# A change to a kernel

A Trainium2 kernel in raw Bass. Each change is traced through the code before it is run; then its result is given, and at the end why.

## The inputs

From the reference program:

~~~python
kernel_name = 'mk_early_fusion_d1_tok_img512_r4_25bf9b'
~~~

The reference program's inputs, by name, type and shape:

~~~text
x: float32 [64, 3, 224, 224]
txt: float32 [64, 32, 128]
L0_tok_conv_w: float32 [768, 128]
L0_tok_conv_b: float32 [128]
L0_tok_cls_token: float32 [1, 1, 128]
L0_tok_pos_embed: float32 [1, 197, 128]
L0_tok_ln1_w: float32 [4, 128]
L0_tok_ln1_b: float32 [4, 128]
L0_tok_qkv_w: float32 [4, 128, 384]
L0_tok_qkv_b: float32 [4, 384]
L0_tok_proj_w: float32 [4, 128, 128]
L0_tok_proj_b: float32 [4, 128]
L0_tok_ln2_w: float32 [4, 128]
L0_tok_ln2_b: float32 [4, 128]
L0_tok_fc1_w: float32 [4, 128, 256]
L0_tok_fc1_b: float32 [4, 256]
L0_tok_fc2_w: float32 [4, 256, 128]
L0_tok_fc2_b: float32 [4, 128]
L0_tok_norm_w: float32 [128]
L0_tok_norm_b: float32 [128]
L0_attn_ln_g: float32 [128]
L0_attn_ln_b: float32 [128]
L0_attn_W_proj: float32 [128, 256]
L0_attn_conv_w: float32 [128, 1, 4]
L0_attn_conv_b: float32 [128]
L0_attn_W_x: float32 [128, 64]
L0_attn_W_dt: float32 [32, 128]
L0_attn_b_dt: float32 [128]
L0_attn_A_log: float32 [128, 16]
L0_attn_D: float32 [128]
L0_ffn_W1: float32 [128, 128]
L0_ffn_b1: float32 [128]
L0_ffn_W2: float32 [128, 128]
L0_ffn_b2: float32 [128]
~~~

## The kernel

This version passes the check below. Parts that the changes do not touch are left out, as marked.

~~~python
from contextlib import ExitStack
import concourse.bass as bass
from concourse import mybir
F32 = mybir.dt.float32
BF16 = mybir.dt.bfloat16
ACT = mybir.ActivationFunctionType
ALU = mybir.AluOpType
AX = mybir.AxisListType
P = 128
ARENA = 33500
CREDIT = 3
def shift(u, d):
    q, par, lq = u
    n = par + d
    return (q + n // 2, n % 2, lq + n // 2)
def V(u, k=1, j=0):
    q, par = u[:2]
    return q * (2 * k) + ((par + CREDIT) * k + j + 1)
def VD(u, n):
    return u[0] * (16 * n) + 16 * n
def early_fusion(nc, x, txt, conv_w, conv_b, cls_token, pos_embed, ln1_w, ln1_b, qkv_w, qkv_b,
                 proj_w, proj_b, ln2_w, ln2_b, fc1_w, fc1_b, fc2_w, fc2_b, norm_w, norm_b,
                 m_ln_g, m_ln_b, m_W_proj, m_conv_w, m_conv_b, m_W_x, m_W_dt, m_b_dt, m_A_log, m_D,
                 f_W1, f_b1, f_W2, f_b2, out, scratch, debug=None):
    B, CH, IMG, _ = x.shape
    D = conv_w.shape[1]
    DEPTH = ln1_w.shape[0]
    NT = pos_embed.shape[1]
    PS = 16
    G = IMG // PS
    NP = G * G
    HEADS, HD = 8, D // 8
# ... lines 33 to 35 left out
    PAIRS = UNITS // 2
    TXT = txt.shape[1]
    S = NT + TXT
# ... lines 39 to 43 left out
    KT = (P, NT - P)
    SCALE = HD ** -0.5
    with ExitStack() as ctx:
# ... lines 47 to 49 left out
        def sem(name):
            if name not in sems:
                sems[name] = ctx.enter_context(nc.semaphore(name))
            return sems[name]
        def passed(eng):
            eng.sem_inc(sem("s_passed"), 1)
# ... lines 56 to 94 left out
        s_const = sem("s_const")
        s_init = sem("s_init")
        s_wl = sem("s_wl")
        s_xl = [sem("s_xl0"), sem("s_xl1")]
        s_posT = sem("s_posT")
        s_pose = sem("s_pose")
        s_emb = sem("s_emb")
        s_hemb = sem("s_hemb")
        NXL = 2 * 2 * CH
        with nc.Block() as block:
# ... lines 105 to 120 left out
            def _(sp):
                for half in range(2):
                    for c in range(CH):
                        r = (half * CH + c) * PS
                        src = conv_w.rearrange("(c i f j) n -> f c i j n", c=CH, i=PS, f=2)[half, c]
                        sp.dma_start(wconv[r:r + PS], src).then_inc(s_wl, 16)
# ... lines 127 to 130 left out
                def load(u):
                    q, par = u
                    for half in range(2):
                        for c in range(CH):
                            for b in range(2):
                                r = (half * CH + c) * PS
                                src = x[bass.ds(q * 4 + (par * 2 + b), 1), c].rearrange(
                                    "b (g i) w -> i (b g) w", i=PS)[:, :, 8 * half:]
                                dst = patches[r:r + PS, par, b].rearrange(
                                    "p (g w) -> p g w", w=IMG)[:, :, 0:IMG - 8 * half]
                                sp.dma_start(dst, src).then_inc(s_xl[par], 16)
                load((0, 0))
                load((0, 1))
                with sp.Fori(1, PAIRS) as q:
                    for par in range(2):
                        sp.wait_ge(s_emb, q * 2 + (par - 1))
                        passed(sp)
                        load((q, par))
            @block.tensor
            def _(pe):
# ... lines 151 to 154 left out
                with pe.Fori(0, PAIRS) as q:
                    for par in range(2):
                        pe.wait_ge(s_xl[par], VD((q, par), NXL))
# ... lines 158 to 164 left out
            def _(dve):
# ... lines 166 to 170 left out
                with dve.Fori(0, PAIRS) as q:
                    for par in range(2):
                        dve.wait_ge(s_emb, q * 2 + (par + 1))
                        dst = h[:, bass.ds(q * (2 * T2) + par * T2, T2)].rearrange("p (b n) -> p b n", n=NT)
                        dve.tensor_tensor(dst[:, :, 1:NT],
# ... lines 176 to 178 left out
        if debug == "embed":
            s_dbg = sem("s_dbg")
# ... lines 181 to 187 left out
        stack = carve(2, 2, HEADS * T2, dt=BF16)
        vaug = carve(2, 2 * 2 * HEADS * 2 * HD)
# ... lines 190 to 195 left out
        mparts = carve(2, 2, 32, dt=BF16)
        mrows = carve(2, NT + 1, dt=BF16)
        sq, rs, y = carve(T2), carve(T2), carve(T2)
        qk32 = carve(2, T2)
        res32 = carve(2, T2)
        parts = carve(3, 2, T2, dt=BF16)
        act = carve(2, T2)
        wqkv_raw = carve(3 * D)
        wqk_perm = carve(2, D)
        bqkv_row = carve(3 * D)
        bqk_perm = carve(2, D)
        wq_f, wk_f, wv_f = carve(D), carve(D), carve(D)
        wproj_pad = carve(2, D)
        wproj_raw = carve(D)
        wfc1_raw = carve(2 * D)
        wfc1_f = carve(2 * D)
        wfc2 = carve(2, D)
        vecs = carve(8)
        bias = carve(8)
        msel = carve(HG, P, dt=BF16)
        L1W, L1B, L2W, L2B, PB, F2B, F1B = 0, 1, 2, 3, 4, 5, 6
        QB, KB, VB, HB, OB = 0, 1, 2, 3, 5
        Q_TERMS = (0, 0, 0, 1, 1, 2)
        K_TERMS = (0, 1, 2, 0, 1, 0)
        NLD = 2 * len(Q_TERMS)
        KROWS = HD * len(Q_TERMS)
        NWL = 4 + 1 + 1 + 1 + 1 + 1 + 1 + 6 + 2
        vau = [vaug[:, p_, :].rearrange("p (b t h c) -> p b t h c", b=2, t=2, h=HEADS) for p_ in range(2)]
        for n_ in ("p_centered p_squared p_vared p_logged p_rstd p_normed p_qk_mm p_v_mm p_qk_out p_v_out "
                   "p_hi p_res p_mid p_lo t_projected t_added t_centered t_squared t_vared t_logged t_rstd "
                   "t_normed t_fc1 t_gelu t_fc2 t_done").split():
            sem(n_)
        for n_ in "a_scores a_max a_hi a_res a_mid a_lo a_mT a_mrows a_keys a_exp a_pv a_sums a_logsum a_rsum a_out".split():
            sem(n_)
        STEPS = 4
        PER = {"a_scores": 8, "a_max": 8, "a_keys": 8, "a_exp": 8}
        W = {n_: PER.get(n_, STEPS) if n_[:2] == "a_" else 1 for n_ in sems if n_[:2] in ("p_", "t_", "a_")}
        def credit(eng, names):
            for n_ in names.split():
# ... lines 235 to 241 stand in the diff
        s_bmm = sem("s_bmm")
        s_bias = sem("s_bias")
        s_zero = sem("s_zero")
        s_ones = sem("s_ones")
        s_sel = sem("s_sel")
        FOLDS, BMMS, BIASES = 8, 2, 4
# ... lines 248 to 284 stand in the diff
                    rnd((base + it, 1, it), prep=True, tail=True)
# ... lines 286 to 291 stand in the diff
        with nc.Block() as block:
            @block.sync
            def _(sp):
                def fold(L):
                    sp.wait_ge(s_zero, 5)
                    done(sp, "t_done", (L * PAIRS - 1, 1, 0))
                    pw = proj_w[bass.ds(L, 1)].rearrange("a (g i d) n -> (a i) d g n", g=2, i=HG)
                    for i in range(HG):
                        sp.dma_start(wproj_pad[32 * i:32 * i + HD], pw[i]).then_inc(s_wld, 16)
                    sp.dma_start(wqkv_raw, qkv_w[bass.ds(L, 1)].rearrange("a k n -> (a k) n")).then_inc(s_wld, 16)
                    sp.dma_start(bqkv_row[0:1], qkv_b[bass.ds(L, 1)]).then_inc(s_wld, 16)
                    sp.dma_start(wproj_raw, proj_w[bass.ds(L, 1)].rearrange("a k n -> (a k) n")).then_inc(s_wld, 16)
                    sp.dma_start(wfc1_raw, fc1_w[bass.ds(L, 1)].rearrange("a k n -> (a k) n")).then_inc(s_wld, 16)
                    f2 = fc2_w[bass.ds(L, 1)].rearrange("a (c k) n -> (a c) k n", c=2)
                    for c in range(2):
                        sp.dma_start(wfc2[:, c, :], f2[c]).then_inc(s_wld, 16)
                    for col, v in ((L1W, ln1_w), (L1B, ln1_b), (L2W, ln2_w), (L2B, ln2_b), (PB, proj_b), (F2B, fc2_b)):
                        sp.dma_start(vecs[:, col:col + 1], v[bass.ds(L, 1)].rearrange("a d -> d a")).then_inc(s_wld, 16)
                    f1b = fc1_b[bass.ds(L, 1)].rearrange("a (c d) -> c d a", c=2)
                    for c in range(2):
                        sp.dma_start(vecs[:, F1B + c:F1B + c + 1], f1b[c]).then_inc(s_wld, 16)
# ... lines 313 to 329 stand in the diff
                def rnd(u, prep, tail):
                    if prep:
                        move(shift(u, 1))
                layers(sp, fold, rnd, chain_only)
                sp.wait_ge(s_stacked[0], VD((DEPTH * PAIRS - 1, 0, 0), NLD))
                sp.wait_ge(s_stacked[1], VD((DEPTH * PAIRS - 1, 1, 0), NLD))
            @block.gpsimd
            def _(pool):
                credit(pool, "p_hi p_res p_mid p_lo")
                pool.memset(vaug, 1.0).then_inc(s_ones, 1)
                pool.memset(msel, 0.0).then_inc(s_sel, 1)
                pool.wait_ge(s_sel, 1)
                for part in range(3):
                    pool.affine_select(out=msel, in_=msel, compare_op=ALU.not_equal, fill=1.0,
                                       base=-HG * part, pattern=[[-1, HG], [0, P]],
                                       channel_multiplier=1).then_inc(s_sel, 1)
                    pool.wait_ge(s_sel, part + 2)
                def split(u):
# ... lines 348 to 354 stand in the diff
                    pool.tensor_tensor(res32, qk32, parts[:, 0], ALU.subtract).then_inc(sems["p_res"], 1)
                    done(pool, "p_res", u)
                    passed(pool)
                    pool.tensor_scalar(parts[:, 1], res32, 1.0, 0.0, ALU.mult, ALU.add).then_inc(sems["p_mid"], 1)
                    done(pool, "p_mid", u)
                    pool.tensor_tensor(parts[:, 2], res32, parts[:, 1], ALU.subtract).then_inc(sems["p_lo"], 1)
                def chain_only(u, what):
                    if what == "prep":
                        split(u)
                def rnd(u, prep, tail):
                    if prep:
                        split(shift(u, 1))
                layers(pool, lambda L: None, rnd, chain_only)
            @block.tensor
            def _(pe):
                credit(pe, "p_centered p_vared p_qk_mm p_v_mm t_projected t_centered t_vared t_fc1 t_fc2 "
                           "a_scores a_mT a_keys a_pv")
                pe.wait_ge(s_sel, 4)
                pe.wait_ge(s_ones, 1)
                pe.wait_ge(s_zero, 5)
                def fold(L):
                    pe.wait_ge(s_fold, L * FOLDS + FOLDS)
                    for col, w, b, ln in ((QB, wqk_perm[:, 0], bqk_perm[:, 0], L1B), (KB, wqk_perm[:, 1], bqk_perm[:, 1], L1B),
                                          (VB, wqkv_raw[:, 2 * D:3 * D], bqkv_row[:, 2 * D:3 * D], L1B),
                                          (HB, wfc1_raw[:, 0:D], None, L2B), (HB + 1, wfc1_raw[:, D:2 * D], None, L2B)):
                        last = pe.matmul(ps[:, 5, col:col + 1], w, vecs[:, ln:ln + 1], start=True, stop=b is None)
                        if b is not None:
                            last = pe.matmul(ps[:, 5, col:col + 1], b, e0[:, :], start=False, stop=True)
                    last.then_inc(s_bmm, 1)
                    pe.wait_ge(s_bias, L * BIASES + 3)
                    pe.matmul(ps[:, 6, 0:1], wproj_raw, bias[:, VB:VB + 1], start=True, stop=True).then_inc(s_bmm, 1)
                def chain(name, u, after):
                    par = u[1]
                    if name == "p_center":
                        done(pe, "t_done", shift(u, -3))
                        done(pe, "p_qk_out", shift(u, -1))
                        done(pe, "p_v_out", shift(u, -1))
                        if after is not None:
                            done(pe, "t_done", after)
# ... lines 394 to 408 left out
                    elif name == "t_proj":
# ... lines 410 to 412 left out
                        done(pe, "a_out", u, STEPS - 1)
# ... lines 414 to 432 left out
                def attend(name, u, i, t):
                    par = u[1]
                    b, g = divmod(i, 2)
                    ap = i % 2
                    qs = stack[0:KROWS, par, 0, :].rearrange("p (h n) -> p h n", h=HEADS)
                    ks = stack[0:KROWS, par, 1, :].rearrange("p (h n) -> p h n", h=HEADS)
                    if name == "scores":
                        if i == 0 and t == 0:
                            pe.wait_ge(s_stacked[par], VD(u, NLD))
                        done(pe, "a_max", u, 2 * i + t - 1)
                        for hh in range(HG):
                            last = pe.matmul(ps[0:KT[t], hh // 2, (hh % 2) * NT:(hh % 2 + 1) * NT],
                                             qs[:, HG * g + hh, b * NT + t * P:b * NT + t * P + KT[t]],
                                             ks[:, HG * g + hh, b * NT:(b + 1) * NT], start=True, stop=True)
                        last.then_inc(sems["a_scores"], 1)
                    elif name == "mrow":
                        done(pe, "a_lo", u, i)
                        done(pe, "a_mrows", u, i - 1)
                        for tt in range(2):
                            last = pe.matmul(ps[0:32, 7, tt * P:tt * P + KT[tt]], mparts[0:KT[tt], ap, tt, :],
                                             identb[0:KT[tt], 0:KT[tt]], start=True, stop=True)
                        last.then_inc(sems["a_mT"], 1)
                    elif name == "keys":
                        if t == 0:
                            done(pe, "a_mrows", u, i)
                        done(pe, "a_exp", u, 2 * i + t - 1)
                        for hh in range(HG):
                            o = ps[0:KT[t], 2 + hh // 2, (hh % 2) * NT:(hh % 2 + 1) * NT]
                            pe.matmul(o, ks[:, HG * g + hh, b * NT + t * P:b * NT + t * P + KT[t]],
                                      qs[:, HG * g + hh, b * NT:(b + 1) * NT], start=True, stop=False)
                            last = pe.matmul(o, msel[:, hh, 0:KT[t]], mrows[:, ap, 0:NT], start=False, stop=True)
                        last.then_inc(sems["a_keys"], 1)
                    elif name == "values":
                        done(pe, "a_exp", u, 2 * i + 1)
                        done(pe, "a_out", u, i - 1)
                        for t_ in range(2):
                            for hh in range(HG):
                                last = pe.matmul(ps[32 * hh:32 * hh + 32, 4, 0:NT], vau[par][0:KT[t_], b, t_, HG * g + hh, :],
                                                 probs[0:KT[t_], ap, t_, hh, :], start=(t_ == 0), stop=(t_ == 1))
                        last.then_inc(sems["a_pv"], 1)
# ... lines 473 to 487 stand in the diff
                           "a_exp a_logsum a_rsum")
                def fold(L):
                    exp_ln_tables()
                    sc.wait_ge(s_bias, L * BIASES + BIASES)
                def exp_ln_tables():
                    sc.preload_act_table_set("natural_log_exp_and_others")
                def rstd(pre, u):
                    done(sc, pre + "_vared", u)
                    sc.activation(rs, ps[:, 6, 0:T2], ACT.Ln, bias=eps_col[:, :]).then_inc(sems[pre + "_logged"], 1)
                    done(sc, pre + "_logged", u)
                    sc.activation(rs, rs, ACT.Exp, scale=-0.5).then_inc(sems[pre + "_rstd"], 1)
                def chain(name, u):
                    if name == "p_center" or name == "t_center":
                        pre = name[0]
                        done(sc, pre + "_centered", u)
                        sc.activation(sq, ps[:, 5, 0:T2], ACT.Square).then_inc(sems[pre + "_squared"], 1)
                    elif name == "p_var" or name == "t_var":
                        rstd(name[0], u)
                    elif name == "p_qk":
                        done(sc, "p_qk_mm", u)
                        done(sc, "p_lo", shift(u, -1))
                        sc.activation(qk32[:, 0, :], ps[:, 5, 0:T2], ACT.Identity, bias=bias[:, QB:QB + 1], scale=SCALE)
                        sc.activation(qk32[:, 1, :], ps[:, 6, 0:T2], ACT.Identity, bias=bias[:, KB:KB + 1]).then_inc(sems["p_qk_out"], 1)
                    elif name == "t_fc1":
                        done(sc, "t_fc1", u)
                        sc.activation(act[:, 0, :], ps[:, 5, 0:T2], ACT.Gelu, bias=bias[:, HB:HB + 1])
                        sc.activation(act[:, 1, :], ps[:, 6, 0:T2], ACT.Gelu, bias=bias[:, HB + 1:HB + 2]).then_inc(sems["t_gelu"], 1)
                        exp_ln_tables()
                def attend(name, u, i, t):
                    ap = i % 2
                    if name == "keys":
                        done(sc, "a_keys", u, 2 * i + t)
                        done(sc, "a_pv", u, i - 2)
                        sc.activation(probs[0:KT[t], ap, t].rearrange("p (a b) n -> p a (b n)", a=2),
                                      ps[0:KT[t], 2:4, 0:2 * NT], ACT.Exp).then_inc(sems["a_exp"], 1)
                    elif name == "values":
                        done(sc, "a_sums", u, i)
                        done(sc, "a_out", u, i - 2)
                        sc.activation(rsum[:, ap], sums[:, ap], ACT.Ln).then_inc(sems["a_logsum"], 1)
                        done(sc, "a_logsum", u, i)
                        sc.activation(rsum[:, ap], rsum[:, ap], ACT.Exp, scale=-1.0).then_inc(sems["a_rsum"], 1)
# ... lines 529 to 543 stand in the diff
                for z in (negmax, mparts, mrows):
                    dve.memset(z, 0.0).then_inc(s_zero, 1)
                dve.memset(wproj_pad, 0.0).then_inc(s_zero, 1)
                dve.memset(bqkv_row, 0.0).then_inc(s_zero, 1)
                def fold(L):
                    dve.wait_ge(s_wld, L * (16 * NWL) + 16 * NWL)
                    for s_ in range(2):
                        dve.tensor_copy(wqk_perm[:, s_].rearrange("p (d h) -> p d h", h=HEADS),
                                        wqkv_raw[:, s_ * D:(s_ + 1) * D].rearrange("p (h d) -> p d h", h=HEADS)).then_inc(s_fold, 1)
                        dve.tensor_copy(bqk_perm[:, s_].rearrange("p (d h) -> p d h", h=HEADS),
                                        bqkv_row[:, s_ * D:(s_ + 1) * D].rearrange("p (h d) -> p d h", h=HEADS)).then_inc(s_fold, 1)
                    dve.wait_ge(s_fold, L * FOLDS + 4)
                    for dst, src, ln in ((wq_f, wqk_perm[:, 0], L1W), (wk_f, wqk_perm[:, 1], L1W),
                                         (wv_f, wqkv_raw[:, 2 * D:3 * D], L1W), (wfc1_f, wfc1_raw, L2W)):
                        dve.tensor_scalar(dst, src, vecs[:, ln:ln + 1], None, ALU.mult).then_inc(s_fold, 1)
                    dve.wait_ge(s_bmm, L * BMMS + 1)
                    dve.tensor_scalar(bias[:, QB:QB + 1], ps[:, 5, QB:QB + 1], SCALE, None, ALU.mult).then_inc(s_bias, 1)
                    dve.tensor_copy(bias[:, KB:VB + 1], ps[:, 5, KB:VB + 1]).then_inc(s_bias, 1)
                    dve.tensor_tensor(bias[:, HB:HB + 2], ps[:, 5, HB:HB + 2], vecs[:, F1B:F1B + 2], ALU.add).then_inc(s_bias, 1)
                    dve.wait_ge(s_bmm, L * BMMS + 2)
                    dve.tensor_tensor(bias[:, OB:OB + 1], ps[:, 6, 0:1], vecs[:, PB:PB + 1], ALU.add).then_inc(s_bias, 1)
                    dve.wait_ge(s_bias, L * BIASES + BIASES)
                def chain(name, u):
                    par = u[1]
                    if name == "p_var" or name == "t_var":
                        pre = name[0]
                        done(dve, pre + "_rstd", u)
                        dve.tensor_tensor(y, ps[:, 5, 0:T2], rs, ALU.mult).then_inc(sems[pre + "_normed"], 1)
                    elif name == "p_v":
                        done(dve, "p_v_mm", u)
                        done(dve, "a_pv", shift(u, -2), STEPS - 1)
                        for t in range(2):
                            src = ps[0:KT[t], 5, :].rearrange("p (b t h c) -> p b t h c", b=2, t=2, h=HEADS)[:, :, t]
                            for b in range(2):
                                last = dve.tensor_copy(vau[par][0:KT[t], b, t, :, 0:HD], src[:, b])
                        last.then_inc(sems["p_v_out"], 1)
                    elif name == "t_proj":
                        done(dve, "t_projected", u)
                        dve.scalar_tensor_tensor(hu(u), ps[:, 5, 0:T2], bias[:, OB:OB + 1], hu(u), ALU.add, ALU.add).then_inc(sems["t_added"], 1)
                    elif name == "t_fc2":
                        done(dve, "t_fc2", u)
                        dve.scalar_tensor_tensor(hu(u), ps[:, 5, 0:T2], vecs[:, F2B:F2B + 1], hu(u), ALU.add, ALU.add).then_inc(sems["t_done"], 1)
                def attend(name, u, i, t):
                    par = u[1]
                    b, g = divmod(i, 2)
                    ap = i % 2
                    mp = mparts[:, ap]
                    if name == "scores":
                        done(dve, "a_scores", u, 2 * i + t)
                        dve.tensor_reduce(negmax[0:KT[t], ap, t], ps[0:KT[t], 0:2, 0:2 * NT].rearrange(
                            "p a (b n) -> p a b n", b=2), AX.X, ALU.max, negate=True).then_inc(sems["a_max"], 1)
                    elif name == "max":
                        done(dve, "a_max", u, 2 * i + 1)
                        done(dve, "a_mT", u, i - 2)
                        dve.tensor_copy(mp[:, :, 0:HG], negmax[:, ap]).then_inc(sems["a_hi"], 1)
                        done(dve, "a_hi", u, i)
                        dve.tensor_tensor(negres[:, ap], negmax[:, ap], mp[:, :, 0:HG], ALU.subtract).then_inc(sems["a_res"], 1)
                        done(dve, "a_res", u, i)
                        dve.tensor_copy(mp[:, :, HG:2 * HG], negres[:, ap]).then_inc(sems["a_mid"], 1)
                        done(dve, "a_mid", u, i)
                        dve.tensor_tensor(mp[:, :, 2 * HG:3 * HG], negres[:, ap], mp[:, :, HG:2 * HG], ALU.subtract).then_inc(sems["a_lo"], 1)
                    elif name == "mrow":
                        done(dve, "a_mT", u, i)
                        done(dve, "a_keys", u, 2 * (i - 2) + 1)
                        dve.tensor_copy(mrows[0:32, ap, 0:NT], ps[0:32, 7, 0:NT]).then_inc(sems["a_mrows"], 1)
                    elif name == "values":
                        done(dve, "a_pv", u, i)
                        done(dve, "a_logsum", u, i - 2)
                        passed(dve)
                        dve.stream_shuffle(sums[:, ap], ps[:, 4, 0:NT], [HD + k % HD for k in range(32)]).then_inc(sems["a_sums"], 1)
                        done(dve, "a_rsum", u, i)
                        done(dve, "t_projected", shift(u, -2))
                        dve.tensor_tensor(onorm[:, par, g, b * NT:(b + 1) * NT], ps[:, 4, 0:NT], rsum[:, ap], ALU.mult).then_inc(sems["a_out"], 1)
# ... lines 617 to 631 stand in the diff
                @block.sync
                def _(sp):
                    sp.dma_start(out, h[:, :]).then_inc(s_dbg, 16)
                    sp.wait_ge(s_dbg, 16)
            return
        at[0] = 0
        txt_rows = carve(2, D)
        hc, skip, yn, zz = carve(S2), carve(S2), carve(S2), carve(S2)
        sq3, rs3 = carve(S2), carve(S2)
        PADW = TAPS - 1
        xpad = carve(2, S + 2 * PADW)
        cv = carve(2, S2)
        ex, op, lg = carve(2 * S2), carve(2 * S2), carve(2 * S2)
        lz = carve(S2)
        dbc = carve(2, S2)
        bres = carve(2, S2)
        uu = carve(2, 2, S2)
        delta = carve(2, 2, S2)
        du = carve(2, 2, S2)
        bcs = carve(2, 2, S2, dt=BF16)
        zg = carve(2, S2)
        res = carve(2, S2)
        decay = carve(2, 2, S2)
        brep = carve(2, 2, S2)
        inp = carve(2, 2, S2)
        state = carve(2, 2, S2)
        prod = carve(2, 2, S2)
        h1, gl, fo = carve(S2), carve(S2), carve(S2)
        rows = carve(2 * 2, D)
        wp_raw, wp_f = carve(2 * D), carve(2 * D)
        wx_pad = carve(D)
        wdt_pad = carve(D)
        w1_raw, w2_raw, w1T, w2T = carve(D), carve(D), carve(D), carve(D)
        diagD = carve(D)
        amat = carve(NS)
        alog = carve(NS)
        mvec = carve(16)
        taps = carve(TAPS)
        bxz = carve(2)
        bsel = carve(2 * NS, P, dt=BF16)
        NW, NB, LG, LB, CB, DTB, DV, B1, B2 = range(9)
        for n_ in ("n_centered n_squared n_vared n_logged n_rstd n_scaled n_normed n_txt n_txt_out "
# ... lines 674 to 679 left out
            sem(n_)
            W[n_] = 2 * TAPS if n_ == "conv_step" else 1
        for n_ in "m_b m_brep m_inp m_c m_decay m_scan m_prod m_sum".split():
            sem(n_)
            W[n_] = NS
        s_txt = [sem("s_txt0"), sem("s_txt1")]
        s_stored = [sem("s_stored0"), sem("s_stored1")]
        s_w3, s_set, s_set2, s_mm3, s_ev3, s_neg = (sem(n_) for n_ in "s_w3 s_set s_set2 s_mm3 s_ev3 s_neg".split())
        PRE = ("n_center", "n_var", "txt", "k_center", "k_var", "g_center", "g_var", "xz", "conv", "z1", "su1", "z2",
               "su2", "z3", "su3", "dbc", "split", "dt", "sd1", "sd2", "sd3", "du")
        POST = ("gate", "f_center", "f_var", "f_1", "f_2", "f_T")
        def ticks3(pre, post):
            chain = (list(POST) if post else []) + (list(PRE) if pre else [])
            yield "start", 0
            for n in range(NS):
                yield "ahead", n + 1
                yield "step", n
                for c in chain[:2]:
                    yield c, 0
                chain = chain[2:]
            assert not chain
        def fusion(eng, rnd, chain_only, at_block=lambda: None):
            first, last = (0, 0, 0), (PAIRS - 1, 1, PAIRS - 1)
            chain_only(first, "pre")
            rnd(first, pre=True, post=False)
            with eng.Fori(0, PAIRS - 1) as it:
                at_block()
                rnd((it, 1, it), pre=True, post=True)
                rnd((it + 1, 0, it + 1), pre=True, post=True)
            at_block()
            rnd(last, pre=False, post=True)
            chain_only(last, "post")
# ... lines 712 to 715 left out
        with nc.Block() as block:
            @block.sync
            def _(sp):
                sp.wait_ge(s_set, 7)
                def put(dst, src):
                    sp.dma_start(dst, src).then_inc(s_w3, 16)
# ... lines 722 to 733 left out
                def load_txt(u):
                    q, par = u[:2]
                    done(sp, "n_txt", shift(u, -2))
                    src = txt[bass.ds(q * 4 + 2 * par, 2)].rearrange("b n d -> (b n) d")
                    sp.dma_start(txt_rows[0:2 * TXT, par, :], src).then_inc(s_txt[par], 16)
# ... lines 739 to 745 left out
                def chain_only(u, what):
# ... lines 747 to 750 left out
                def rnd(u, pre, post):
# ... lines 752 to 755 left out
                fusion(sp, rnd, chain_only)
                for par in range(2):
                    sp.wait_ge(s_stored[par], VD((PAIRS - 1, par, 0), 2))
            @block.gpsimd
            def _(pool):
# ... lines 761 to 773 left out
                def chain(name, u):
                    par = u[1]
                    if name in ("su1", "sd1"):
                        pre = name[:2]
                        done(pool, pre + "_exp", u)
                        passed(pool)
# ... lines 780 to 785 left out
                    elif name == "split":
# ... lines 787 to 789 left out
                        passed(pool)
# ... lines 791 to 794 left out
                        passed(pool)
# ... lines 796 to 799 left out
                        passed(pool)
# ... lines 801 to 810 left out
                def chain_only(u, what):
                    for name in (PRE if what == "pre" else POST):
                        chain(name, u)
                def rnd(u, pre, post):
                    for name, n in ticks3(pre, post):
                        if name == "start":
                            inputs(u, 0)
                        elif name == "ahead" and n < NS:
                            inputs(u, n)
                        elif name in PRE:
                            chain(name, shift(u, 1))
                fusion(pool, rnd, chain_only)
            @block.tensor
            def _(pe):
# ... lines 825 to 834 left out
                def center_of(src, pre):
                    pe.matmul(ps[:, 6, 0:src.shape[-1]], center[:, :], src, start=True, stop=True).then_inc(sems[pre + "_centered"], 1)
# ... lines 837 to 839 left out
                def chain(name, u, after=None):
# ... lines 841 to 847 left out
                    elif name == "txt":
                        pe.wait_ge(s_txt[par], VD(u, 1))
# ... lines 850 to 921 left out
                def chain_only(u, what):
                    for name in (PRE if what == "pre" else POST):
                        chain(name, u, u)
                def rnd(u, pre, post):
                    for name, n in ticks3(pre, post):
# ... lines 927 to 929 left out
                        elif name == "ahead":
# ... lines 931 to 936 left out
                        elif name in PRE:
                            chain(name, shift(u, 1))
                        else:
                            chain(name, shift(u, -1), u)
                fusion(pe, rnd, chain_only)
            @block.scalar
            def _(sc):
# ... lines 944 to 946 left out
                def exp_ln_tables():
                    sc.preload_act_table_set("natural_log_exp_and_others")
                exp_ln_tables()
# ... lines 950 to 966 left out
                def exp_neg_abs(dst, src, pre, u):
                    sc.activation(dst, src, ACT.Abs).then_inc(sems[pre + "_abs"], 1)
                    done(sc, pre + "_abs", u)
                    sc.activation(dst, dst, ACT.Exp, scale=-1.0).then_inc(sems[pre + "_exp"], 1)
                def chain(name, u):
# ... lines 972 to 1008 left out
                    elif name == "f_1":
                        done(sc, "f_mm1", u)
                        sc.activation(gl, ps[:, 6, 0:S2], ACT.Gelu, bias=mvec[:, B1:B1 + 1]).then_inc(sems["f_gelu"], 1)
                        exp_ln_tables()
                    elif name == "f_T":
                        done(sc, "f_T", u)
                        pu = shift(u, -1)
                        sc.wait_ge(s_stored[pu[1]], VD(pu, 2))
# ... lines 1017 to 1032 left out
                def chain_only(u, what):
                    for name in (PRE if what == "pre" else POST):
                        chain(name, u)
                def rnd(u, pre, post):
                    for name, n in ticks3(pre, post):
                        if name == "start" or (name == "ahead" and n < NS):
                            rep_b(u, n)
                            decays(u, n)
                        elif name in PRE:
                            chain(name, shift(u, 1))
                        elif name in POST:
                            chain(name, shift(u, -1))
                fusion(sc, rnd, chain_only, exp_ln_tables)
            @block.vector
            def _(dve):
# ... lines 1048 to 1056 left out
                def conv(u):
# ... lines 1058 to 1060 left out
                    for k in range(TAPS):
                        for v, off in ((vf, k), (vb, 2 * PADW - k)):
                            src = xpad[:, :, off:off + S]
                            if k == 0:
                                dve.tensor_scalar(v, src, taps[:, 0:1], mvec[:, CB:CB + 1], ALU.mult, ALU.add).then_inc(sems["conv_step"], 1)
                            else:
                                done(dve, "conv_step", u, j - 2)
                                dve.scalar_tensor_tensor(v, src, taps[:, k:k + 1], v, ALU.mult, ALU.add).then_inc(sems["conv_step"], 1)
                            j += 1
                def chain(name, u):
# ... lines 1071 to 1104 left out
                    elif name in ("su3", "sd3"):
                        pre = name[:2]
                        done(dve, pre + "_cor", u)
                        if pre == "su":
                            done(dve, "m_sum", shift(u, -2), 0)
                            dst = uu[:, par]
                        else:
                            done(dve, "m_decay", shift(u, -2), NS - 1)
                            dst = delta[:, par]
                        dve.scalar_tensor_tensor(flat(dst), flat(cv), 0.0, lg, ALU.max, ALU.add).then_inc(sems[pre + "_out"], 1)
# ... lines 1115 to 1131 left out
                def chain_only(u, what):
                    for name in (PRE if what == "pre" else POST):
                        chain(name, u)
                def rnd(u, pre, post):
                    for name, n in ticks3(pre, post):
                        if name == "step":
                            step(u, n)
                        elif name in PRE:
                            chain(name, shift(u, 1))
                        elif name in POST:
                            chain(name, shift(u, -1))
                fusion(dve, rnd, chain_only)
# ... lines 1144 to 1149 left out
def kernel(**inputs):
    import numpy as _np
    import concourse.bacc as _bacc
    from concourse.bass_utils import run_bass_kernel_spmd as _run
# ... lines 1154 to 1161 left out
    scratch = nc.dram_tensor("scratch", (2, 3, 2, dim, 2 * tokens), BF16, kind="Internal").ap()
    early_fusion(nc, *args, out, scratch)
    r = _run(nc, [arrays], core_ids=[0])
    return r.results[0]["out_0"]
~~~

## The check

Each version is built for the chip and then run in the instruction-level simulator with its race detector on. The run must end, and the outputs must be finite and agree with the reference within bounds. A version can fail by a data race, a semaphore race, a deadlock, NaN or inf, wrong values, a read of memory that it has not written, or a refusal by the build. The simulator fills memory that was never written with NaN and refuses most reads of bytes that still belong to an earlier tile.

## Change 1, to the kernel above

~~~diff
--- before.py
+++ after.py
@@ -235,7 +235,6 @@
                 eng.sem_inc(sems[n_], CREDIT * W[n_])
         def done(eng, name, u, j=0):
             eng.wait_ge(sems[name], V(u, W[name], j))
-        s_parted = [sem("s_parted0"), sem("s_parted1")]
         s_stacked = [sem("s_stacked0"), sem("s_stacked1")]
         s_wld = sem("s_wld")
         s_fold = sem("s_fold")
@@ -248,37 +247,40 @@
         def ticks(prep, tail):
             chain = (["p_center", "p_var", "p_qk", "p_v"] if prep else []) + (
                 ["t_proj", "t_center", "t_var", "t_fc1", "t_fc2"] if tail else [])
-            yield "scores", 0, 0
-            yield "scores", 0, 1
-            yield "max", 0, 0
-            yield "mrow", 0, 0
+            def link():
+                if chain:
+                    yield chain.pop(0), 0, 0, 0
             for i in range(STEPS):
-                if i + 1 < STEPS:
-                    yield "scores", i + 1, 0
-                yield "keys", i, 0
-                if chain:
-                    yield chain.pop(0), 0, 0
-                if i + 1 < STEPS:
-                    yield "scores", i + 1, 1
-                    yield "max", i + 1, 0
-                yield "keys", i, 1
-                if chain:
-                    yield chain.pop(0), 0, 0
-                if i + 1 < STEPS:
-                    yield "mrow", i + 1, 0
-                if i > 0:
-                    yield "values", i - 1, 0
-                if chain:
-                    yield chain.pop(0), 0, 0
-            yield "values", STEPS - 1, 0
-            for c in chain:
-                yield c, 0, 0
-        def layers(eng, fold, rnd, chain_only, at_block=lambda: None):
+                ahead = (0, i + 1) if i + 1 < STEPS else (1, 0) if prep else None
+                behind = (0, i - 1) if i > 0 else (-1, STEPS - 1) if tail else None
+                if ahead:
+                    yield "scores", *ahead, 0
+                yield "keys", 0, i, 0
+                yield from link()
+                if ahead:
+                    yield "scores", *ahead, 1
+                    yield "max", *ahead, 0
+                yield "keys", 0, i, 1
+                yield from link()
+                if behind:
+                    yield "values", *behind, 0
+                if ahead:
+                    yield "mrow", *ahead, 0
+                if i % 2 == 1:
+                    yield from link()
+            yield from ((c, 0, 0, 0) for c in chain)
+        def begin():
+            yield "scores", 0, 0, 0
+            yield "scores", 0, 0, 1
+            yield "max", 0, 0, 0
+            yield "mrow", 0, 0, 0
+        def layers(eng, fold, rnd, chain_only, run=lambda u, steps: None, at_block=lambda: None):
             with eng.Fori(0, DEPTH) as L:
                 base = L * PAIRS
                 fold(L)
                 first, last = (base, 0, 0), (base + (PAIRS - 1), 1, PAIRS - 1)
                 chain_only(first, "prep")
+                run(first, begin())
                 rnd(first, prep=True, tail=False)
                 with eng.Fori(0, PAIRS - 1) as it:
                     at_block()
@@ -286,6 +288,7 @@
                     rnd((base + it + 1, 0, it + 1), prep=True, tail=True)
                 at_block()
                 rnd(last, prep=False, tail=True)
+                run(last, (("values", 0, STEPS - 1, 0),))
                 chain_only(last, "tail")
         PREP = ("p_center", "p_var", "p_qk", "p_v")
         TAIL = ("t_proj", "t_center", "t_var", "t_fc1", "t_fc2")
@@ -313,17 +316,12 @@
                 def move(u):
                     par = u[1]
                     done(sp, "p_lo", u)
-                    sp.dma_start(scratch[par].rearrange("a s p n -> p (a s) n"),
-                                 parts_flat).then_inc(s_parted[par], 16)
-                    sp.wait_ge(s_parted[par], VD(u, 1))
-                    passed(sp)
                     done(sp, "a_keys", shift(u, -2), 7)
                     passed(sp)
                     for side, terms in ((0, Q_TERMS), (1, K_TERMS)):
                         for t, part in enumerate(terms):
-                            src = scratch[par, part, side].rearrange("(d h) n -> d (h n)", h=HEADS)
-                            sp.dma_start(stack[t * HD:(t + 1) * HD, par, side, :], src).then_inc(s_stacked[par], 16)
-                parts_flat = parts.rearrange("p a s n -> p (a s) n")
+                            dst = stack[t * HD:(t + 1) * HD, par, side, :].rearrange("d (h n) -> d h n", h=HEADS)
+                            sp.dma_start(dst, parts[:, part, side, :]).then_inc(s_stacked[par], 16)
                 def chain_only(u, what):
                     if what == "prep":
                         move(u)
@@ -348,7 +346,7 @@
                     par = u[1]
                     done(pool, "p_qk_out", u)
                     pu = shift(u, -1)
-                    pool.wait_ge(s_parted[pu[1]], VD(pu, 1))
+                    pool.wait_ge(s_stacked[pu[1]], VD(pu, NLD))
                     passed(pool)
                     pool.tensor_scalar(parts[:, 0], qk32, 1.0, 0.0, ALU.mult, ALU.add).then_inc(sems["p_hi"], 1)
                     done(pool, "p_hi", u)
@@ -473,15 +471,18 @@
                 def chain_only(u, what):
                     for name in (PREP if what == "prep" else TAIL):
                         chain(name, u, shift(u, -1) if what == "prep" else u)
+                def run(u, steps):
+                    for name, d, i, t in steps:
+                        attend(name, shift(u, d), i, t)
                 def rnd(u, prep, tail):
-                    for name, i, t in ticks(prep, tail):
+                    for name, d, i, t in ticks(prep, tail):
                         if name in PREP:
                             chain(name, shift(u, 1), None)
                         elif name in TAIL:
                             chain(name, shift(u, -1), shift(u, 1) if prep else u)
                         else:
-                            attend(name, u, i, t)
-                layers(pe, fold, rnd, chain_only)
+                            attend(name, shift(u, d), i, t)
+                layers(pe, fold, rnd, chain_only, run)
             @block.scalar
             def _(sc):
                 credit(sc, "p_squared p_logged p_rstd p_qk_out t_squared t_logged t_rstd t_gelu "
@@ -529,15 +530,18 @@
                 def chain_only(u, what):
                     for name in (PREP if what == "prep" else TAIL):
                         chain(name, u)
+                def run(u, steps):
+                    for name, d, i, t in steps:
+                        attend(name, shift(u, d), i, t)
                 def rnd(u, prep, tail):
-                    for name, i, t in ticks(prep, tail):
+                    for name, d, i, t in ticks(prep, tail):
                         if name in PREP:
                             chain(name, shift(u, 1))
                         elif name in TAIL:
                             chain(name, shift(u, -1))
                         else:
-                            attend(name, u, i, t)
-                layers(sc, fold, rnd, chain_only, exp_ln_tables)
+                            attend(name, shift(u, d), i, t)
+                layers(sc, fold, rnd, chain_only, run, exp_ln_tables)
             @block.vector
             def _(dve):
                 credit(dve, "p_normed p_v_out t_added t_normed t_done a_max a_hi a_res a_mid a_lo a_mrows a_sums a_out")
@@ -617,15 +621,18 @@
                 def chain_only(u, what):
                     for name in (PREP if what == "prep" else TAIL):
                         chain(name, u)
+                def run(u, steps):
+                    for name, d, i, t in steps:
+                        attend(name, shift(u, d), i, t)
                 def rnd(u, prep, tail):
-                    for name, i, t in ticks(prep, tail):
+                    for name, d, i, t in ticks(prep, tail):
                         if name in PREP:
                             chain(name, shift(u, 1))
                         elif name in TAIL:
                             chain(name, shift(u, -1))
                         else:
-                            attend(name, u, i, t)
-                layers(dve, fold, rnd, chain_only)
+                            attend(name, shift(u, d), i, t)
+                layers(dve, fold, rnd, chain_only, run)
         if debug == "layers":
             s_dbg = sem("s_dbg")
             with nc.Block() as block:
~~~

### Trace

1. The hunks in order.
 - `s_parted` is removed.
 - `ticks` now yields four fields and interleaves `scores` of the next unit and `values` of the previous one. `begin` is added, and `layers` gains `run`.
 - `run(first, begin())` goes before the first round, and `run(last, values STEPS-1)` goes before the tail chain.
 - `move` reads `parts` in SBUF directly and writes `stack`, without the trip through `scratch`.
 - The pool's `split` waits on `s_stacked[pu[1]]` instead of `s_parted`.
 - The PE, ScalarE and DVE `rnd` functions call `attend(name, shift(u, d), i, t)` and pass `run`. PSUM banks 0-1 (scores), 2-3 (keys), 4 (values), 5-6 (chain) and 7 (mrow) keep their roles.

2. Removed semaphore: does anyone still wait on it? The printed users were `move` and `split`, and both are edited. `split` needs `parts` free of readers. The DMAs of `move(pu)` are now the readers, and each of the 12 (`NLD`) adds 16. `VD(pu, NLD)` = 16·12·(q+1) is the full count for that parity. For the first unit, `shift((0,0,0),-1)` gives q = -1 and the target is 0, so it passes. The Trainium skill says only the full count means that all engines landed. Could the next same-parity batch fill this count early? That batch comes from `move(pu+2)`, which waits for `p_lo` of pu+2 and `a_keys` of pu. The first of these follows the pool's wait on this semaphore, so the batches do not overlap.

3. `move`: `done(sp, "p_lo", u)` covers all three parts. Each pool op is chained by `p_hi`, `p_res`, `p_mid` and `p_lo`, and `p_lo` is last. `stack[.., par]` was last read by `scores` and `keys` of u-2, and `done(sp, "a_keys", shift(u, -2), 7)` covers them, since PE issues those scores before its keys and matmuls complete in order. In the new order scores of u-2 still precede its last keys.

4. DMA operands: the destination is `[16, 8, T2]` (d h n). The source is `parts[:, part, side, :]`, `[128, T2]`. Element order agrees: the source partition is d·8+h, which is the order `wqk_perm` builds ("p (d h)"), and the destination walks d, h, n. Partition steps occur only in dim 0 on both sides, the form the Trainium skill allows. Dtype is BF16 on both sides, so no cast. Whether the builder takes differing ranks with equal counts is not printed; this stays a small open risk.

5. Steady round (prep and tail), unit u, with chain p_center, p_var, p_qk, p_v, t_proj, t_center, t_var, t_fc1, t_fc2.
 - i=0: scores(1,0), keys(0,0), p_center, scores(1,1), max 1, keys(0,1), p_var, values(u-1,3), mrow 1.
 - i=1: scores(2,0), keys(1,0), p_qk, scores(2,1), max 2, keys(1,1), p_v, values(u,0), mrow 2, t_proj.
 - i=2: two links, t_center and t_var.
 - i=3: scores(u+1; 0,0), keys, t_fc1, the rest, t_fc2, values(u,2), mrow(u+1,0).

 `t_proj` for u-1 waits `a_out` (u-1, 3). Its values step was issued at i=0, so the wait can be met here.

6. Cross-unit waits in that round. `scores` of u+1 waits `s_stacked[par]`, which needs `p_qk`, issued at i=1; it is issued at i=3, so no cycle. Its `a_max` wait has j = -1, which is the last of u because `V` is linear over units. For max(u+1,0), `a_mT` at j=-2 is mrow(u,2), issued at i=1. For mrow(u+1,0), `a_keys` at 2·(0-2)+1 = -3 is keys(u; 2, t=1), issued at i=2. ScalarE keys(u,1) waits `a_pv` (u,-1) = (u-1,3), which PE issued at i=0. These close by program order on PE.

7. Shared buffers. `p_v` writes `vau` of parity u+1 after `done(dve, "a_pv", shift(u, -2), STEPS - 1)`, which means values(u-1,3), issued at i=0 before `p_v` at i=1. PSUM bank 4 is rewritten only after `done(pe, "a_out", u, i - 1)`. For `onorm`, `t_projected` of u-2 comes in round u-1. None of these shows an unordered access.

8. First round (prep, no tail): `behind` is None at i=0 and the chain is the four prep links. `begin()` issued scores(0), max(0) and mrow(0) after the prep chain, and the sync and pool engines use the default `run`, which does nothing; their `move`/`split` of the first unit run in `chain_only`. This round ends with values(first,2) and values(first,3) left over. The next round picks up (-1,3).

9. Last round: `rnd(last, prep=False, tail=True)`. The chain is now `["t_proj", "t_center", "t_var", "t_fc1", "t_fc2"]`. At i=0: `ahead` = (0,1), `behind` = (-1,3). The yields are:
 - `scores` (1,0), `keys` (0,0), then `yield from link()`, which pops `t_proj`
 - `scores` (1,1), `max`, `keys` (0,1), link = `t_center`
 - only then `yield "values", *behind, 0`

 Is `t_proj` too early? PE runs `chain("t_proj", shift(u,-1), u)`, and the printed line inside is `done(pe, "a_out", u, STEPS - 1)`, so the target is `a_out` of (u-1, 3).

10. Numbers: let n = 2q+par for unit u-1. The target is `V` = 4(n+3)+3+1 = 4n+16. The credit supplies 12, all earlier units 4n, and steps 0 to 2 of u-1 supply 3: in total 4n+15. The missing increment is DVE's `a_out` in `attend("values", u-1, 3)`, behind `done(dve, "a_pv", u, i)`. That `a_pv` increment is PE's matmul group for values(u-1,3), which stands after `t_proj` in PE's own stream. PE waits at 4n+15 for ever.

11. Could another path issue that group earlier? The previous round ends its `behind` values at (0,2), and `run(last, (("values", 0, STEPS - 1, 0),))` concerns unit `last`, later still. DVE is in the same order: its `t_proj` waits `t_projected`, also ahead of values(-1,3). The extra lines 410-411 cannot remove the printed wait. The cycle is reached in layer 0, whatever the timing.

12. Weighing: prologue, first round and steady rounds order their accesses, and the direct SBUF-to-SBUF move keeps full-count waits. The remaining early risk is a build refusal of the 3-D against 2-D DMA shapes, which no printed line settles. The certain fault is the last round of each layer, where removing the prep links pulls `t_proj` ahead of the carried-over `values` step. The forecast is that the run stops with PE waiting on `a_out` and DVE on `t_projected`.

Verdict before the run: it deadlocks (chance of passing: 3 in 100).

### Result

The version deadlocked.

~~~text
DeadlockException: Deadlock detected!
simulate(): machine quiescent with 14 timeline(s) still parked — deadlock:
  Core 0: PE waits for DVE, DVE waits for PE.
  The program has branches, so an instruction said to be still to come may never run.
  Core 0: PE is stuck at I-1527 (Matmult, kernel.py:413): a_out (Sem150) is 135 and must be >= 136. DVE I-2368 (TensorTensor, kernel.py:620) adds 1 on each pass of its loop, and DVE is stuck in that loop at I-2774; 15 more instructions would add to it.
  Core 0: DVE is stuck at I-2774 (TensorScalarPtr, kernel.py:586): t_projected (Sem124) is 33 and must be >= 34. PE I-1111 (Matmult, kernel.py:413) adds 1 on each pass of its loop, and PE is stuck in that loop at I-1527; 3 more instructions would add to it.
  Core 0: ACT is stuck at I-2094 (EventSemaphore, just before kernel.py:522): a_keys (Sem144) is 273 and must be >= 274. PE I-760 (Matmult, kernel.py:461) adds 1 on each pass of its loop, and PE is stuck in that loop at I-1527; 31 more instructions would add to it.
  Core 0: PL is stuck at I-5954 (FusedRegOps, just before kernel.py:351): p_qk_out (Sem118) is 35 and must be >= 36. ACT I-1779 (Activation, kernel.py:511) adds 1 on each pass of its loop, and ACT is stuck in that loop at I-2094; 3 more instructions would add to it.
  Core 0: SP is stuc
~~~

## Why change 1 failed

Another version passed the same check. Against the failing version:

~~~diff
--- before.py
+++ after.py
@@ -247,8 +247,8 @@
         def ticks(prep, tail):
             chain = (["p_center", "p_var", "p_qk", "p_v"] if prep else []) + (
                 ["t_proj", "t_center", "t_var", "t_fc1", "t_fc2"] if tail else [])
-            def link():
-                if chain:
+            def link(i=STEPS):
+                if chain and (prep or i > 0):
                     yield chain.pop(0), 0, 0, 0
             for i in range(STEPS):
                 ahead = (0, i + 1) if i + 1 < STEPS else (1, 0) if prep else None
@@ -256,12 +256,12 @@
                 if ahead:
                     yield "scores", *ahead, 0
                 yield "keys", 0, i, 0
-                yield from link()
+                yield from link(i)
                 if ahead:
                     yield "scores", *ahead, 1
                     yield "max", *ahead, 0
                 yield "keys", 0, i, 1
-                yield from link()
+                yield from link(i)
                 if behind:
                     yield "values", *behind, 0
                 if ahead:
~~~

In the last round of each layer, `rnd(last, prep=False, tail=True)`, the chain holds only tail links. At i=0 `ticks` yields `keys`, then `yield from link()` pops `t_proj`, and only later comes `yield "values", *behind, 0`, which is (-1, 3).

PE's `t_proj` for unit u-1 waits on `done(pe, "a_out", u, STEPS - 1)`. With n=2q+par the target is 4(n+3)+3+1 = 4n+16. The message gives 136, so n=30, and `a_out` is at 135: steps 0 to 2 have counted. The missing increment is DVE's `values` step 3. In DVE's stream it stands after its own `t_proj`, which waits on `t_projected`: n+4 = 34, and it is at 33. PE's step-3 matmuls are also behind its `t_proj`. ACT's wait, `a_keys` at 274, is for the second keys of unit 31, which fits a stop right after the first keys.

The repair's `if chain and (prep or i > 0)`, with `link(i)` at both calls, emits no link at i=0 when there is no prep. `values` (-1, 3) then comes first. This cures the cycle.

The rule comes from the code: each engine meets its waits in program order. A chip would hang too, since no increment could ever arrive.

The trace in hindsight. The forecast was right. Steps 9 and 10 decided it, and 4n+15 against 4n+16 matches 135 against 136 at n=30.

Step 8 is false in "This round ends with values(first,2) and values(first,3) left over": at i=3 `behind` is (0, 2), so only step 3 is left over, as step 11 itself says of a previous round.

The passing version settles step 4's doubt for the build and simulator: the builder accepts the 3-D against 2-D DMA. It also keeps the cross-unit waits of steps 6 and 7 and the `s_stacked` reuse of step 2. Step 11's remark on left-out lines 410-411 was not needed: the message places PE's wait at `a_out`.

To carry over. When a change carries a step over into the next round of a software pipeline, write out the yield order for every flag combination, the last round above all. With the prep links gone, a tail link can move ahead of the carried-over step whose semaphore it waits on.
